# A change to a kernel

A Trainium2 kernel in Tile for eight cores. Each change is traced through the code before it is run; then its result is given, and at the end why.

## The inputs

From the reference program:

~~~python
kernel_name = 'mk_adj_preln_d4_adj_r2_574c8e'
~~~

The reference program's inputs, by name, type and shape, before any split over the cores:

~~~text
x: bfloat16 [4096, 128]
adj: bfloat16 [4096, 4096]
L0_gnn_W: bfloat16 [128, 128]
L0_gnn_a: bfloat16 [64]
L1_gnn_W_self: bfloat16 [128, 128]
L1_gnn_W_neigh: bfloat16 [128, 128]
L2_gnn_W_msg: bfloat16 [128, 128]
L2_gnn_b_msg: bfloat16 [128]
L2_gnn_W_ih: bfloat16 [384, 128]
L2_gnn_W_hh: bfloat16 [384, 128]
L2_gnn_b_ih: bfloat16 [384]
L2_gnn_b_hh: bfloat16 [384]
L3_gnn_embed: bfloat16 [128, 128]
L3_gnn_layer: bfloat16 [256, 128]
L3_gnn_embed_bias: bfloat16 [128]
L3_gnn_layer_bias: bfloat16 [128]
~~~

## The kernel

This version passes the check below. Parts that the changes do not touch are left out, as marked.

~~~python
import numpy as np
from concourse import bass, mybir
from concourse.masks import make_identity
BF = mybir.dt.bfloat16
F32 = mybir.dt.float32
A = mybir.AluOpType
F = mybir.ActivationFunctionType
X = mybir.AxisListType.X
ALL = [list(range(8))]
CORES = ("core_a", "core_b", "hbm")
LNEXP = "natural_log_exp_and_others"
TANH = "exp_and_others"
LN_EPS = 1e-5
SCALE = float(np.float32(1.0 / np.sqrt(32)))
EPS = 1e-7
MAXT = float(np.float32(1.0 - 1e-6))
MAXT2 = MAXT * MAXT
SCLIP = 40.0
WSAFE = (39.0 / SCALE) ** 2 / 128.0
TINY = 1e-30
def input_shard_spec():
    return {"x": (CORES, None), "adj": (CORES, None)}
class Order:
    def __init__(self):
        self.ops, self.last, self.readers, self.fill, self.base = [], {}, {}, [], 0.0
    def op(self, eng, dur, r, w, fn, lat=0.13, prio=None):
        i = len(self.ops)
        if prio is None:
            prio = self.base + (200.0 if eng == "T" else 0.0)
        deps = {}
        for k in r.split():
            if k in self.last:
                deps[self.last[k]] = True
            self.readers.setdefault(k, []).append(i)
        for k in w.split():
            for j in self.readers.get(k, []):
                if j != i:
                    deps.setdefault(j, self.ops[j][0] != eng)
            if k in self.last:
                deps.setdefault(self.last[k], self.ops[self.last[k]][0] != eng)
            self.readers[k] = []
            self.last[k] = i
        self.ops.append((eng, dur, fn, deps, lat, prio))
        return i
    def emit(self, filler, step):
        n = len(self.ops)
        succ = [[] for _ in range(n)]
        for i, o in enumerate(self.ops):
            for j, raw in o[3].items():
                succ[j].append((i, raw))
        path = [0.0] * n
        for i in range(n - 1, -1, -1):
            o = self.ops[i]
            path[i] = o[1] + max([path[s] + (o[4] if raw else 0.0) for s, raw in succ[i]], default=0.0)
        need = [len(o[3]) for o in self.ops]
        ready = [0.0] * n
        free, out, left = {}, [], n
        cand = [i for i in range(n) if need[i] == 0]
        done = {}
        while cand:
            best = None
            for i in cand:
                e = self.ops[i][0]
                t = max(ready[i], free.get(e, 0.0))
                key = (t, -(path[i] + self.ops[i][5]), i)
                if best is None or key < best:
                    best = key
            t, _, i = best
            e = self.ops[i][0]
            near = [(-(path[j] + self.ops[j][5]), j) for j in cand
                    if self.ops[j][0] == e and max(ready[j], free.get(e, 0.0)) < max(t + 0.5 * self.ops[i][1], t + 1e-6)]
            i = min(near)[1]
            t = max(ready[i], free.get(e, 0.0))
            eng, dur, fn, deps, lat, _ = self.ops[i]
            if eng == "T":
                for after, before, name in self.fill:
                    if (after is None or after in done) and before not in done:
                        f = max(free.get("T", 0.0), done.get(after, 0.0))
                        k = int((t - f - 0.05) / step)
                        if k > 0:
                            out.append((f, -1, lambda k=k, name=name: filler(name, k)))
                        break
            cand.remove(i)
            done[i] = t + dur
            out.append((t, i, fn))
            free[eng] = t + dur
            for s, raw in succ[i]:
                ready[s] = max(ready[s], t + dur + (lat if raw else 0.0))
                need[s] -= 1
                if need[s] == 0:
                    cand.append(s)
        out.sort(key=lambda o: (o[0], o[1]))
        for _, _, fn in out:
            if fn is not None:
                fn()
def kernel(tc, ins, outs):
    nc = tc.nc
    V, S, T, G = nc.vector, nc.scalar, nc.tensor, nc.gpsimd
# ... lines 99 to 101 left out
    with contextlib.ExitStack() as es:
# ... lines 103 to 106 left out
        def bank(tag, shape, dt=F32):
            return pp.tile(shape, dt, name=tag, tag=tag, bufs=1)
        def nextbank(kind, n, shape, dt):
            turn[kind] += 1
            return bank(f"{kind}{turn[kind] % n}", shape, dt)
        def big(shape, dt=F32):
            return nextbank("g", 4, shape, dt)
        def sm(shape, dt=F32):
            return nextbank("s", 2, shape, dt)
        def acc(a, shape):
            return bank(f"x{a}", shape)
        cnt = [0]
        def t_(shape, dt=F32, name="t"):
            cnt[0] += 1
            return cp.tile(shape, dt, name=f"{name}_{cnt[0]}")
        tabs = []
        def table(name, after=()):
            p = S.preload_act_table_set(name)
            for i in after:
                tc.add_manual_dep(p.ins, i.ins.name, mybir.DependencyInfo(
                    mybir.DependencyClass.NoSync, mybir.DependencyReason.DATA), reason="table order")
            tabs.append(p)
        def act(*args, **kw):
            i = S.activation(*args, **kw)
            tc.add_manual_dep(i.ins, tabs[-1].ins.name, mybir.DependencyInfo(
                mybir.DependencyClass.NoSync, mybir.DependencyReason.DATA), reason="table order")
            return i
        E = mybir.EngineType
# ... lines 135 to 141 left out
        def aload(r):
            nc.sync.dma_start(out=an[r], in_=adj[:, 512 * r:512 * r + 512].rearrange("(p k) j -> p k j", p=128))
# ... lines 144 to 152 left out
        ones2 = t_([2, 128], BF, "ones2")
# ... lines 154 to 156 left out
        onec = t_([128, 1], BF, "onec")
# ... lines 158 to 160 left out
        tiny = t_([128, 1], F32, "tiny")
        G.memset(tiny[:], TINY)
        PW = 142
        x0r = t_([128, 8, 4, PW], BF, "x0r")
        hr = [[t_([128, 8, 1, 128], BF, f"hr{l}{k}") for k in range(4)] for l in range(3)]
# ... lines 166 to 169 left out
        def bcast(dst, src, si):
            inc = cc.remote_dma_broadcast_einops(
                dst[:].rearrange("p r k f -> p r (k f)"), src.rearrange("p k f -> p (k f)"),
                remote_sem=cc.sems[si], repeat="R p f -> S p R f")
            cc.wait_inc(cc.sems[si], inc, acquire=[dst[:]])
        def nosync(i, ref):
            tc.add_manual_dep(i.ins, ref.ins.name, mybir.DependencyInfo(
                mybir.DependencyClass.NoSync, mybir.DependencyReason.DATA), reason="order")
            return i
        dum = t_([128, 256], BF, "dum")
        V.memset(dum[:], 0.5)
        def col(ap, n):
            return ap.rearrange("p (n o) -> p n o", o=1)
        def stats(xt, n):
            st = wk.tile([128, n, 6], F32, name="st")
            mv = wk.tile([128, n, 2], F32, name="mv")
            for k in range(n):
                V.bn_stats(st[:, k], xt[:, k])
            for k in range(n):
                V.bn_aggr(mv[:, k], st[:, k])
            return mv
        def centred(xt, mv, n, dt):
            xc = wk.tile([128, n, 128], dt, name="xc")
            for k in range(n):
                V.tensor_scalar(xc[:, k], xt[:, k], mv[:, k, 0:1], 0.0, A.subtract, A.max)
            return xc
        def rstd(mv, n):
            lv = wk.tile([128, n], F32, name="lv")
            act(lv[:], mv[:, :, 1], F.Ln, bias=epst[:])
            rs = wk.tile([128, n], F32, name="rs")
            return lv, rs, act(rs[:], lv[:], F.Exp, scale=-0.5)
        def transposed(h, n, dst, eng="v"):
            pt = sm([128, n, 128], BF)
            for k in range(n):
                T.transpose(pt[:, k], h[:, k], idb[:])
            if eng == "v":
                V.tensor_copy(dst[:], pt[:])
            else:
                S.copy(dst[:], pt[:])
# ... lines 209 to 262 left out
        def wload(name, shape, src):
            w = t_(shape, BF, name)
            nc.sync.dma_start(out=w[:], in_=src)
            return w
# ... lines 267 to 272 left out
        brow = t_([2, 512], BF, "brow")
# ... lines 274 to 284 left out
        at = [[ata[:, 4 * r + 2 * q:4 * r + 2 * q + 2] for q in range(2)] for r in range(8)]
        ac0 = [acc(a, [128, 2, 256]) for a in range(2)]
        def atrans(r):
            for q in range(2):
                pa = big([128, 2, 4, 128], BF)
                for jj in range(2):
                    for k in range(4):
                        T.transpose(pa[:, jj, k], an[r][:, k, 2 * q + jj::4], idb[:])
                if q == 0:
                    V.tensor_copy(at[r][q], pa[:].rearrange("p j k i -> p j (k i)"))
                else:
                    S.copy(at[r][q], pa[:].rearrange("p j k i -> p j (k i)"))
        def attend(r):
            for a in range(2):
                for jk in range(4):
                    for kk in range(2):
                        k = 2 * a + kk
                        T.matmul(ac0[a][:, kk, 0:133], at[r][jk // 2][:, jk % 2, 128 * k:128 * k + 128],
                                 x0r[:, r, jk, 0:133], start=(r == 0 and jk == 0 and kk == 0),
                                 stop=(r == 7 and jk == 3), skip_group_check=True)
        fp = sm([1, 4])
        T.matmul(fp[:], onec[:], wq[:], start=True, stop=True)
        fm = t_([1, 1], F32, "fm")
        V.tensor_reduce(fm[:], fp[:], X, A.max)
        flag = t_([1, 1], mybir.dt.int32, "flag")
        V.tensor_scalar(flag[:], fm[:], WSAFE, None, A.is_gt)
# ... lines 311 to 321 left out
        def true_max_attention():
            xg = x0r[:].rearrange("p r j f -> p (r j) f")
            re = cp.tile([128, 32, 4], F32, name="re")
            s32 = cp.tile([128, 32, 4], F32, name="s32")
            V.reciprocal(re[:], xg[:, :, 128:132])
            V.tensor_tensor(s32[:], xg[:, :, 134:138], xg[:, :, 138:142], A.add)
            mx = cp.tile([128, 8, 16], F32, name="mx")
            with tc.For_i(0, 8, 1) as r:
                sb = []
                for h in range(4):
                    sb.append(big([128, 4, 128])[:])
                    for jk in range(4):
                        for c in (134, 138):
                            T.matmul(sb[h][:, jk], x0r[:, bass.ds(r, 1), jk, c + h].broadcast_to([128, 128]), idb[:],
                                     start=(c == 134), stop=(c == 138))
                for k in range(4):
                    pen = cp.tile([128, 1, 512], F32, name="pen", tag="pen", bufs=1)
                    V.tensor_scalar(pen[:], ana[:, bass.ds(r, 1), k], 1e30, -1e30, A.mult, A.add)
                    for h in range(4):
                        tm = cp.tile([128, 4, 128], F32, name="tm", tag="tm", bufs=1)
                        V.tensor_tensor(tm[:], pen[:, 0].rearrange("p (q j) -> p j q", j=4), sb[h], A.add)
                        V.tensor_reduce(mx[:, bass.ds(r, 1), 4 * k + h], tm[:], mybir.AxisListType.XY, A.max)
            mi = cp.tile([128, 16], F32, name="mi")
            V.tensor_reduce(mi[:], mx[:].rearrange("p r c -> p c r"), X, A.max)
            mh = cp.tile([128, 2, 4, 4], BF, name="mh")
            V.tensor_copy(mh[:, 0], mi[:].rearrange("p (k h) -> p k h", k=4))
            V.tensor_tensor(mh[:, 1], mi[:].rearrange("p (k h) -> p k h", k=4), mh[:, 0], A.subtract)
            mb = cp.tile([128, 4, 512], F32, name="mb")
# ... lines 350 to 356 left out
            zero = cp.tile([128, 264], BF, name="zero")
            V.memset(zero[:], 0.0)
            xpx = cp.tile([128, 4, 33], BF, name="xpx")
            V.memset(xpx[:], 1.0)
            fa = [sm([128, 2, 4, 33]) for _ in range(2)]
            for a in range(2):
                T.matmul(fa[a][:].rearrange("p k h d -> p (k h d)"), zero[:, 0:128], zero[:], start=True, stop=True)
            with tc.For_i(0, 32, 1) as g:
                V.tensor_tensor(xpx[:, :, 0:32], xg[:, bass.ds(g, 1), 0:128].rearrange("p o (h d) -> p (o h) d", h=4),
                                re[:, bass.ds(g, 1)].rearrange("p o h -> p h o").broadcast_to([128, 4, 32]), A.mult)
                for h in range(4):
                    dd = cp.tile([128, 512], F32, name="dd", tag="dd", bufs=1)
                    V.tensor_scalar(dd[:], mb[:, h], s32[:, bass.ds(g, 1), h], -60.0 / SCALE, A.subtract, A.max)
                    pe = cp.tile([128, 512], BF, name="pe", tag="pe", bufs=1)
                    S.activation(pe[:], dd[:], F.Exp, scale=-SCALE)
                    pt = cp.tile([128, 512], BF, name="pt", tag="pt", bufs=1)
                    V.tensor_tensor(pt[:], pe[:], ata[:, bass.ds(g, 1)].rearrange("p o i -> p (o i)"), A.mult)
                    for k in range(4):
                        T.matmul(fa[k // 2][:, k % 2, h], pt[:, 128 * k:128 * k + 128], xpx[:, h],
                                 start=False, stop=True, skip_group_check=True)
            for a in range(2):
                rf = cp.tile([128, 2, 4], F32, name=f"rf{a}")
                V.reciprocal(rf[:], fa[a][:, :, :, 32])
                for kk in range(2):
                    tf = cp.tile([128, 4, 32], F32, name="tf", tag="tf", bufs=1)
# ... lines 382 to 389 left out
        rest.__enter__()
        od = Order()
        op = od.op
        TS, DS, AS = 0.2, 0.072, 0.097
        slots, marks = {}, {}
        def new(tag, shape, dt=F32):
            slots[tag] = bank(tag, shape, dt)
            return slots[tag]
        def filler(tag, n):
            if slots.get("fill") != tag:
                new(tag, [128, 512])
                slots["fill"] = tag
            for _ in range(n):
                T.matmul(slots[tag][:, 0:256], dum[:, 0:128], dum[:], start=True, stop=True, skip_group_check=True)
        def send(dst, src, si, r, w, dur=0.728):
            op("P", 0.06, r, w + "t", lambda: bcast(dst, src, si), lat=0.3)
            op("DMA", dur, w + "t", w, None, lat=0.9)
        def ln_relu(c, x, h, key, out):
            st, mv = t_([128, 6], F32, "st"), t_([128, 2], F32, "mv")
            lv, rs = t_([128, 1], F32, "lv"), t_([128, 1], F32, "rs")
            xc = t_([128, 128], BF, "xc")
            k = f"{out}_"
            op("D", 0.2, key, k + "st", lambda: V.bn_stats(st[:], x))
            op("D", 0.075, k + "st", k + "mv", lambda: V.bn_aggr(mv[:], st[:]))
            op("A", 0.19, k + "mv tab", k + "lv", lambda: S.activation(lv[:], mv[:, 1:2], F.Ln, bias=epst[:]))
            op("D", 0.196, key + " " + k + "mv", k + "xc",
               lambda: V.tensor_scalar(xc[:], x, mv[:, 0:1], 0.0, A.subtract, A.max))
            op("A", 0.094, k + "lv tab", k + "rs", lambda: S.activation(rs[:], lv[:], F.Exp, scale=-0.5))
            op("D", 0.163, k + "xc " + k + "rs", out, lambda: V.tensor_scalar(h, xc[:], rs[:], None, A.mult))
        def trans2(tag, src, dst, r, w, ev="A"):
            def go():
                pt = new(tag, [128, 2, 128], BF)
                for kk in range(2):
                    T.transpose(pt[:, kk], src[:, kk], idb[:])
            op("T", 0.15, r, "b" + tag, go, lat=TS)
            if ev == "A":
                op("A", 0.264, "b" + tag, w, lambda: S.copy(dst[:], slots[tag][:]))
            else:
                op("D", 0.198, "b" + tag, w, lambda: V.tensor_copy(dst[:], slots[tag][:]))
        def aggregate(l, a, k, tag, n, prio):
            for g in range(4):
                def go(g=g):
                    if n == 0 and g == 0:
                        new(tag, [128, 256])
                    for r in range(2 * g, 2 * g + 2):
                        T.matmul(slots[tag][:, 0:256], hr[l][k][:, r, 0], ata[:, 4 * r + k, 256 * a:256 * a + 256],
                                 start=(n == 0 and r == 0), stop=(n == 3 and r == 7), skip_group_check=True)
                i = op("T", 0.26, f"hr{l}{k}", "b" + tag, go, lat=TS, prio=prio)
                marks.setdefault(f"agg{l}{a}", i)
        op("T", 0.0, "", "bx0", None)
        op("T", 0.55, "", "bx1", None)
        x1 = [t_([128, 2, 128], F32, "x1") for _ in range(2)]
        h1 = [t_([128, 2, 128], BF, "h1") for _ in range(2)]
        rdeg = [t_([128, 2], F32, "rdeg") for _ in range(2)]
        def layer0(c):
            a, kk = c // 2, c % 2
            ac = ac0[a][:, kk]
            rd, t1 = t_([128, 4], F32, "rd"), t_([128, 128], F32, "t1")
            op("D", 0.09, f"bx{a}", f"rd{c}", lambda: V.reciprocal(rd[:], ac[:, 128:132]))
            op("D", 0.2, f"bx{a} rd{c}", f"t1{c}", lambda: V.tensor_tensor(
                t1[:].rearrange("p (h d) -> p h d", h=4), ac[:, 0:128].rearrange("p (h d) -> p h d", h=4),
                rd[:].rearrange("p (h o) -> p h o", o=1).broadcast_to([128, 4, 32]), A.mult))
            op("D", 0.263, f"t1{c}", f"x1{c}", lambda: V.scalar_tensor_tensor(
                x1[a][:, kk], t1[:], gate[:], xf[a][:, kk], A.mult, A.add))
            ln_relu(c, x1[a][:, kk], h1[a][:, kk], f"x1{c}", f"h1{c}")
            send(hr[0][c], h1[a][:, kk:kk + 1], 1 + c, f"h1{c}", f"hr0{c}")
        for c in range(4):
            layer0(c)
        wmsgt = t_([128, 128], BF, "wmsgt")
        wiht = t_([128, 3, 128], BF, "wiht")
        whht = t_([128, 3, 128], BF, "whht")
        brs = t_([2, 512], BF, "brs")
        bmf = t_([128, 1], F32, "bmf")
        def wtrans():
            pt = new("s0", [128, 7, 128], BF)
            T.transpose(pt[:, 0], wmsg[:], idb[:])
            for g in range(3):
                T.transpose(pt[:, 1 + (g + 1) % 3], wih[:, g], idb[:])
                T.transpose(pt[:, 4 + g], whh[:, g], idb[:])
        op("T", 0.5, "", "bs0", wtrans, lat=TS)
        op("D", 0.131, "bs0 h13", "wmsgt", lambda: V.tensor_copy(wmsgt[:], slots["s0"][:, 0]))
        op("D", 0.265, "bs0 h13", "wiht", lambda: V.tensor_copy(wiht[:], slots["s0"][:, 1:4]))
        op("D", 0.198, "bs0 h13", "whht", lambda: V.tensor_copy(whht[:, 0:2], slots["s0"][:, 4:6]))
        op("D", 0.131, "bs0 h13 whht", "whht",
           lambda: V.tensor_scalar(whht[:, 2], slots["s0"][:, 6], 0.5, None, A.mult))
        op("D", 0.169, "h13", "brs", lambda: V.tensor_copy(brs[:, 0:384], brow[:, 0:384]))
        op("D", 0.102, "h13 brs", "brs", lambda: V.tensor_scalar(brs[:, 384:512], brow[:, 384:512], 0.5, None, A.mult))
        op("D", 0.07, "h13", "bmf", lambda: V.tensor_copy(bmf[:], bmsg[:]))
        def sq_cat(wt, bb, name):
            c = t_([128, 130], BF, name)
            tmp, s1 = t_([128, 128], F32, name + "t"), t_([128, 1], F32, name + "s")
            op("P", 0.4, "h13", name, lambda: G.tensor_copy(c[:, 0:128], wt))
            op("P", 0.6, "h13", name + "t", lambda: G.tensor_tensor(tmp[:], wt, bb[:], A.mult))
            op("D", 0.2, name + "t", name + "s", lambda: V.tensor_reduce(s1[:], tmp[:], X, A.add))
            op("D", DS, name + "s " + name, name, lambda: V.tensor_copy(c[:, 128:129], s1[:]))
            op("D", DS, name + "s " + name, name, lambda: V.tensor_tensor(c[:, 129:130], s1[:], c[:, 128:129], A.subtract))
            return c
        ecat = sq_cat(emb[:], b1, "ecat")
        tcat = sq_cat(lay[:, 0], b2, "tcat")
        bcat = sq_cat(lay[:, 1], b2, "bcat")
        def norms(bb, name):
            tmp, s1 = t_([128, 128], F32, name + "t"), t_([128, 4], F32, name)
            op("P", 0.6, "h13", name + "t", lambda: G.tensor_tensor(tmp[:], bb[:], bb[:], A.mult))
            op("D", 0.2, name + "t", name, lambda: V.tensor_reduce(s1[:, 0:1], tmp[:], X, A.add))
            op("D", DS, name, name + "1", lambda: V.tensor_scalar(s1[:, 1:2], s1[:, 0:1], 1.0, None, A.add))
            op("D", DS, name, name + "2", lambda: V.tensor_scalar(s1[:, 2:3], s1[:, 0:1], -2.0, 2.0, A.mult, A.add))
            op("D", DS, name, name + "3", lambda: V.tensor_scalar(s1[:, 3:4], s1[:, 0:1], -4.0, 4.0, A.mult, A.add))
            return s1
        y1, y2 = norms(b1, "y1"), norms(b2, "y2")
        xs = [t_([128, 2, 128], F32, "xs") for _ in range(2)]
        for a in range(2):
            for k in range(4):
                aggregate(0, a, k, f"g{a}", k, 100.0 - 10.0 * a)
        def own1(a):
            ht = t_([128, 2, 128], BF, "ht1")
            trans2(f"s{a}", h1[a], ht, f"h1{2 * a} h1{2 * a + 1}", f"ht1{a}")
            def mm():
                ps = new(f"g{2 + a}", [128, 2, 128])
                for kk in range(2):
                    T.matmul(ps[:, kk], ht[:, kk], wself[:], start=True, stop=True)
            i = op("T", 0.15, f"ht1{a}", f"bg{2 + a}", mm, lat=TS)
            op("D", 0.335, f"bg{2 + a} x1{2 * a} x1{2 * a + 1}", f"xs{a}",
               lambda: V.tensor_tensor(xs[a][:], slots[f"g{2 + a}"][:], x1[a][:], A.add))
            op("D", DS, f"bx{a} h13", f"rg{a}", lambda: V.tensor_scalar(rdeg[a][:], ac0[a][:, :, 132], 1.0, None, A.max))
            op("D", DS, f"rg{a}", f"rdeg{a}", lambda: V.reciprocal(rdeg[a][:], rdeg[a][:]))
            return i
        owns = [own1(a) for a in range(2)]
        od.fill.append((None, owns[1], "g3"))
        x2 = [t_([128, 2, 128], F32, "x2") for _ in range(2)]
        h2 = [t_([128, 2, 128], BF, "h2") for _ in range(2)]
        xh = [t_([128, 2, 128], F32, "xh") for _ in range(2)]
        def rows1(a):
            ag = t_([128, 256], BF, "ag1")
            for kk in range(2):
                sl = slice(128 * kk, 128 * kk + 128)
                op("D", 0.198, f"bg{a}", f"ag1{a}{kk}", lambda sl=sl: V.tensor_copy(ag[:, sl], slots[f"g{a}"][:, sl]))
            def mm(kk):
                if kk == 0:
                    new("s0", [128, 2, 128])
                T.matmul(slots["s0"][:, kk], ag[:, 128 * kk:128 * kk + 128], wneigh[:], start=True, stop=True)
            for kk in range(2):
                c = 2 * a + kk
                marks[f"pq{a}"] = op("T", 0.08, f"ag1{a}{kk}", "bs0" if kk == 0 else f"pq{a}", lambda kk=kk: mm(kk), lat=TS)
                op("D", 0.263, ("bs0" if kk == 0 else f"bs0 pq{a}") + f" rdeg{a} xs{a}", f"x2{c}",
                   lambda kk=kk: V.scalar_tensor_tensor(x2[a][:, kk], slots["s0"][:, kk], rdeg[a][:, kk:kk + 1],
                                                        xs[a][:, kk], A.mult, A.add))
                ln_relu(c, x2[a][:, kk], h2[a][:, kk], f"x2{c}", f"h2{c}")
                send(hr[1][c], h2[a][:, kk:kk + 1], 5 + c, f"h2{c}", f"hr1{c}")
            op("P", 0.62, f"h2{2 * a} h2{2 * a + 1}", f"xh{a}",
               lambda: G.tensor_tensor(xh[a][:], x2[a][:], h2[a][:], A.add))
        for a in range(2):
            rows1(a)
        op("A", 1.283, "", "tab", lambda: S.preload_act_table_set(TANH))
        GK = ["g2", "g3", "g0", "g1"]
        def own2(a):
            ht = t_([128, 2, 128], BF, "ht2")
            trans2("s1", h2[a], ht, f"h2{2 * a} h2{2 * a + 1}", f"ht2{a}")
            for kk in range(2):
                tag = GK[2 * a + kk]
                def bias(tag=tag):
                    T.matmul(new(tag, [128, 512])[:], ones2[:], brs[:], start=True, stop=True)
                def mm(tag=tag, kk=kk):
                    T.matmul(slots[tag][:, 128:512], ht[:, kk], whht[:].rearrange("p g d -> p (g d)"),
                             start=False, stop=True, skip_group_check=True)
                op("T", 0.25, "brs", "b" + tag, bias, lat=TS)
                op("T", 0.2, f"ht2{a} whht", "b" + tag, mm, lat=TS)
        own2(0)
        for k in range(4):
            aggregate(1, 0, k, "x0", k, 80.0)
        own2(1)
        for k in range(4):
            aggregate(1, 1, k, "x1", k, 30.0)
        x3 = [t_([128, 2, 128], F32, "x3") for _ in range(2)]
        def gru(a):
            ag, mt = t_([128, 256], BF, "ag2"), t_([128, 2, 128], BF, "mt")
            trz, vv, uu = t_([128, 2, 256], BF, "trz"), t_([128, 2, 128], F32, "vv"), t_([128, 2, 128], F32, "uu")
            nn, bz, bh = t_([128, 2, 128], BF, "nn"), t_([128, 2, 128], BF, "bz"), t_([128, 2, 128], BF, "bh")
            xa, mm_ = t_([128, 2, 128], F32, "xa"), t_([128, 2, 128], BF, "mm")
            for kk in range(2):
                sl = slice(128 * kk, 128 * kk + 128)
                op("D", 0.198, f"bx{a}", f"ag2{a}{kk}", lambda sl=sl: V.tensor_copy(ag[:, sl], slots[f"x{a}"][:, sl]))
            def one(kk):
                tag, c, sl = GK[2 * a + kk], 2 * a + kk, slice(128 * kk, 128 * kk + 128)
                op("T", 0.06, f"ag2{a}{kk} wmsgt", f"bs{kk}",
                   lambda: T.matmul(new(f"s{kk}", [128, 128])[:], wmsgt[:], ag[:, sl], start=True, stop=True), lat=TS)
                if kk == 0:
                    op("D", 0.258, f"bs{kk} bmf", f"mt{c}",
                       lambda: V.tensor_scalar(mt[:, kk], slots[f"s{kk}"][:], bmf[:], 0.0, A.add, A.max))
                else:
                    op("A", 0.251, f"bs{kk} bmf", f"mt{c}",
                       lambda: S.activation(mt[:, kk], slots[f"s{kk}"][:], F.Relu, bias=bmf[:]))
                op("T", 0.25, f"mt{c} wiht", "b" + tag, lambda: T.matmul(
                    slots[tag][:, 0:384], mt[:, kk], wiht[:].rearrange("p g d -> p (g d)"), start=False, stop=True,
                    skip_group_check=True), lat=TS)
                op("A", 0.264, f"b{tag} tab", f"trz{c}",
                   lambda: S.activation(trz[:, kk], slots[tag][:, 128:384], F.Tanh, scale=0.5))
                op("D", 0.202, f"b{tag} trz{c}", f"uu{c}", lambda: V.scalar_tensor_tensor(
                    uu[:, kk], trz[:, kk, 0:128], 1.0, slots[tag][:, 384:512], A.add, A.mult))
                op("D", 0.202, f"b{tag} uu{c}", f"vv{c}",
                   lambda: V.tensor_tensor(vv[:, kk], uu[:, kk], slots[tag][:, 0:128], A.add))
                op("A", 0.19, f"vv{c} tab", f"nn{c}", lambda: S.activation(nn[:, kk], vv[:, kk], F.Tanh))
                op("D", 0.1, f"trz{c}", f"bz{c}",
                   lambda: V.tensor_scalar(bz[:, kk], trz[:, kk, 128:256], -0.5, 0.5, A.mult, A.add))
                op("P", 0.35, f"bz{c} h2{c}", f"bh{c}",
                   lambda: G.tensor_tensor(bh[:, kk], bz[:, kk], h2[a][:, kk], A.mult))
                op("P", 0.383, f"bh{c} xh{a}", f"xa{c}",
                   lambda: G.tensor_tensor(xa[:, kk], xh[a][:, kk], bh[:, kk], A.subtract))
                op("D", 0.135, f"bz{c} nn{c}", f"mm{c}",
                   lambda: V.tensor_tensor(mm_[:, kk], bz[:, kk], nn[:, kk], A.mult))
                op("D", 0.202, f"mm{c} xa{c}", f"x3{c}",
                   lambda: V.tensor_tensor(x3[a][:, kk], mm_[:, kk], xa[:, kk], A.add))
            for kk in range(2):
                one(kk)
        for a in range(2):
            gru(a)
        op("A", 1.283, "", "tab", lambda: S.preload_act_table_set(LNEXP))
        def sq2(shape=2, name="q"):
            return t_([128, shape] if isinstance(shape, int) else [128] + shape, F32, name)
        class Small:
            def __init__(self, p):
                self.p = p
            def k(self, names):
                return " ".join(self.p + n if not n.startswith("=") else n[1:] for n in names.split())
            def d(self, r, w, fn, dur=DS):
                op("D", dur, self.k(r), self.k(w), fn)
            def a(self, r, w, out, in_, f, dur=AS, **kw):
                op("A", dur, self.k(r) + " tab", self.k(w), lambda: S.activation(out, in_, f, **kw))
        def mobius(s, rn, dot, y, yk, e, w=2):
            d2, A0, A1 = sq2(w), sq2(w), sq2(w)
# ... lines 619 to 636 left out
        def early(a):
            s = Small(f"e{a}_")
            st, mv = t_([128, 2, 6], F32, "st3"), t_([128, 2, 2], F32, "mv3")
            z3, ht = t_([128, 2, 128], BF, "z3"), t_([128, 2, 128], BF, "ht3")
            lv, rv, rs = sq2(), sq2(), sq2()
            sz, su, ub = sq2(), sq2(), sq2()
            junk = [t_([128, 128], BF, "junk") for _ in range(4)]
            for kk in range(2):
# ... lines 645 to 647 left out
                op("D", 0.196, f"mv3{c} x3{c}", f"z3{c}", lambda kk=kk: V.tensor_scalar(
                    z3[:, kk], x3[a][:, kk], mv[:, kk, 0:1], 0.0, A.subtract, A.max))
            c0, c1 = f"{2 * a}", f"{2 * a + 1}"
            trans2("s0", z3, ht, f"z3{c0} z3{c1}", f"ht3{a}", "D")
            def mm():
                pu = new(f"x{a}", [128, 2, 256])
                for kk in range(2):
                    T.matmul(pu[:, kk, 0:130], ht[:, kk], ecat[:], start=True, stop=True)
            op("T", 0.2, f"ht3{a} ecat", f"bx{a}", mm, lat=TS)
            for kk in range(2):
                if a == 0:
                    op("D", 0.202, f"z3{kk}", f"sz{kk}", lambda kk=kk: V.scalar_tensor_tensor(
                        junk[kk][:], z3[:, kk], 1.0, z3[:, kk], A.mult, A.mult, accum_out=sz[:, kk:kk + 1]))
                    continue
                op("A", 0.29, f"z3{2 * a + kk}", f"sz{2 * a + kk}", lambda kk=kk: S.activation(
                    junk[kk][:], z3[:, kk], F.Square, accum_out=sz[:, kk:kk + 1]))
            op("A", 0.19, f"mv3{c0} mv3{c1} tab", s.k("lv"), lambda: S.activation(lv[:], mv[:, :, 1], F.Ln, bias=epst[:]))
            op("D", DS, f"mv3{c0} mv3{c1}", s.k("ve"), lambda: V.tensor_scalar(rs[:], mv[:, :, 1], LN_EPS, None, A.add))
            s.d("ve", "rv", lambda: V.reciprocal(rv[:], rs[:]), 0.094)
            pu = lambda: slots[f"x{a}"]
            for kk in range(2):
                op("A", 0.26, f"bx{a}", f"su{2 * a + kk}", lambda kk=kk: S.activation(
                    junk[2 + kk][:], pu()[:, kk, 0:128], F.Square, accum_out=su[:, kk:kk + 1]))
            op("D", DS, f"bx{a}", s.k("dot"), lambda: V.tensor_reduce(ub[:], pu()[:, :, 128:130], X, A.add))
            n2 = s3[:, 2 * a:2 * a + 2]
            op("D", DS, f"sz{c0} sz{c1} " + s.k("rv"), s.k("s3"), lambda: V.tensor_tensor(n2, sz[:], rv[:], A.mult))
            fc, lf, lm, n3, lc3, rsz, at3, al = sq2([2, 2]), sq2([2, 2]), sq2(), sq2(), sq2(), sq2(), sq2(), sq2()
            lz = sq2()
            s.d("s3", "fc", lambda: V.tensor_scalar(fc[:, 0], n2, EPS * EPS, MAXT2, A.max, A.min))
            s.d("s3 fc", "fd", lambda: V.tensor_scalar(fc[:, 1], n2, EPS * EPS, None, A.max))
            s.a("fc fd", "lf", lf[:], fc[:], F.Ln)
            s.a("fc", "lm", lm[:], fc[:, 0], F.Ln, scale=-1.0, bias=1.0)
            s.a("lf", "n3", n3[:], lf[:, 0], F.Exp, scale=0.5)
            s.a("n3", "lc3", lc3[:], n3[:], F.Ln, bias=1.0)
            s.d("lf lv", "lz", lambda: V.tensor_tensor(lz[:], lf[:, 1], lv[:], A.add))
            s.a("lz", "rsz", rsz[:], lz[:], F.Exp, scale=-0.5)
            s.d("lm lc3", "at3", lambda: V.scalar_tensor_tensor(at3[:], lm[:], -0.5, lc3[:], A.mult, A.add))
            s.d("at3 rsz", "al", lambda: V.scalar_tensor_tensor(al[:], at3[:], -2.0, rsz[:], A.mult, A.mult))
            lu, nu, rnu, ev, e = sq2(), sq2(), sq2(), sq2(), sq2()
            op("A", 0.19, f"su{c0} su{c1} tab", s.k("lu"), lambda: S.activation(lu[:], su[:], F.Ln, bias=tiny[:]))
            s.a("lu", "nu", nu[:], lu[:], F.Exp, scale=0.5)
            s.a("lu", "rn", rnu[:], lu[:], F.Exp, scale=-0.5)
# ... lines 690 to 698 left out
            s.d("p g", "pg", lambda: V.tensor_tensor(pg[:], p[:], g[:], A.mult))
            s.d("qq dc0", "dc", lambda: V.scalar_tensor_tensor(l4i[:, 3], qq[:], EPS, dc0[:], A.mult, A.max))
            s.d("qq pg =y1", "sg", lambda: V.scalar_tensor_tensor(sg[:], qq[:], y1[:, 0:1], pg[:], A.mult, A.add), 0.1)
            ey = sq2()
            s.d("e =y13", "ey", lambda: V.tensor_scalar(ey[:], e[:], y1[:, 3:4], None, A.mult))
            s.d("dc sg", "i0", lambda: V.scalar_tensor_tensor(l4i[:, 0], l4i[:, 3], EPS * EPS, sg[:], A.mult, A.max))
            s.d("dc i0", "i1", lambda: V.scalar_tensor_tensor(l4i[:, 1], l4i[:, 3], MAXT2, l4i[:, 0], A.mult, A.min))
            s.d("dc ey", "i2", lambda: V.scalar_tensor_tensor(l4i[:, 2], l4i[:, 3], 1.0 - MAXT2, ey[:], A.mult, A.max))
            s.a("dc i0 i1 i2", "l4", l4[:], l4i[:], F.Ln)
            bts, ovs = [], []
            for kk in range(2):
# ... lines 710 to 713 left out
                else:
                    op("P", 0.574, s.k("cb"), s.k(f"bt{kk}"),
                       lambda bt=bt, kk=kk: G.tensor_scalar(bt[:], b1[:], cb[:, kk:kk + 1], None, A.mult))
                op("D", 0.263, s.k(f"cu bt{kk} =bx{a}"), s.k(f"ov{kk}"),
                   lambda bt=bt, ov=ov, kk=kk: V.scalar_tensor_tensor(
                       ov[:], pu()[:, kk, 0:128], cu[:, kk:kk + 1], bt[:], A.mult, A.add))
                ovs.append(ov)
            ln2, lk, lo, no, lc, k1, kf0, kf = [sq2() for _ in range(8)]
            s.d("l4", "ln2", lambda: V.tensor_tensor(ln2[:], l4[:, 1], l4[:, 3], A.subtract))
            s.d("l4", "lk", lambda: V.tensor_tensor(lk[:], l4[:, 0], l4[:, 3], A.add))
            s.d("l4", "lo", lambda: V.tensor_tensor(lo[:], l4[:, 2], l4[:, 3], A.subtract))
            s.a("ln2", "no", no[:], ln2[:], F.Exp, scale=0.5)
            s.a("no", "lc", lc[:], no[:], F.Ln, bias=1.0)
            s.a("lk", "k1", k1[:], lk[:], F.Exp, scale=-0.5)
            s.d("lo lc", "kf0", lambda: V.scalar_tensor_tensor(kf0[:], lo[:], -0.5, lc[:], A.mult, A.add))
            s.d("kf0 k1", "kf", lambda: V.tensor_tensor(kf[:], kf0[:], k1[:], A.mult))
            for kk in range(2):
# ... lines 731 to 733 left out
                    op("D", 0.196, s.k(f"kf ov{kk}"), f"lh{c}", lambda lh=lh, kk=kk: V.tensor_scalar(
                        lh[:, 0], ovs[kk][:], kf[:, kk:kk + 1], None, A.mult))
                else:
                    op("A", 0.293, s.k(f"kf ov{kk}"), f"lh{c}", lambda lh=lh, kk=kk: S.activation(
                        lh[:, 0], ovs[kk][:], F.Copy, scale=kf[:, kk:kk + 1]))
                send(hr[2][c], lh[:], 9 + c, f"lh{c}", f"hr2{c}")
            s.a(f"lv =lh{c0} =lh{c1}", "rs", rs[:], lv[:], F.Exp, scale=-0.5)
            def mm2():
                pl = new("s1", [128, 2, 256])
                for kk in range(2):
                    T.matmul(pl[:, kk, 0:130], ht[:, kk], tcat[:], start=True, stop=True)
            marks[f"pl{a}"] = op("T", 0.2, f"ht3{a} tcat", "bs1", mm2, lat=TS)
            pcp = t_([128, 2, 130], F32, "pcp")
            pc, pb = pcs[:, 2 * a:2 * a + 2], ppb[:, 2 * a:2 * a + 2]
            for kk in range(2):
                op("A", 0.253, "bs1 " + s.k("rs"), s.k(f"pcp{kk}"), lambda kk=kk: S.activation(
                    pcp[:, kk], slots["s1"][:, kk, 0:130], F.Copy, scale=rs[:, kk:kk + 1]))
                op("A", 0.29, s.k(f"pcp{kk}"), s.k(f"pc{kk}"), lambda kk=kk: S.activation(
                    junk[kk][:], pcp[:, kk, 0:128], F.Square, accum_out=pc[:, kk:kk + 1]))
            s.d("pcp0 pcp1", "pb", lambda: V.tensor_reduce(pb, pcp[:, :, 128:130], X, A.add))
            pps.append(pcp)
        def post():
            s = Small("p_")
            n2, pc, pb = s3, pcs, ppb
            sa, sb, qb = sq2(4), sq2(4), sq2(4)
            wt = t_([128, 4, 128], F32, "wt")
            la, na, rna, ea, q, p, r, pr, t, dl, nn2 = [sq2(4) for _ in range(11)]
            pqs = [t_([128, 2, 130], F32, "pqs") for _ in range(2)]
            both = lambda n: " ".join(f"e{a}_{n}{kk}" for a in range(2) for kk in range(2))
            def half(a):
                tag = f"g{2 + a}"
                acc_ = lambda: slots[tag]
                pq = lambda: slots[f"s{a}"]
                sq, ag = t_([128, 256], BF, "sqa"), t_([128, 256], BF, "ag3")
                op("A", 0.27, "b" + tag, f"sqa{a}", lambda: S.activation(sq[:], acc_()[:, 0:256], F.Square))
                op("D", 0.33, "b" + tag, f"ag3{a}", lambda: V.tensor_copy(ag[:], acc_()[:, 0:256]))
                def mmn():
                    if a == 0:
                        new("g0", [128, 4])
                    for kk in range(2):
                        c = 2 * a + kk
                        T.matmul(slots["g0"][:, c:c + 1], sq[:, 128 * kk:128 * kk + 128], onec[:], start=True, stop=True)
                op("T", 0.1, f"sqa{a}", "bg0", mmn, lat=TS)
                def mmq():
                    pq = new(f"s{a}", [128, 2, 256])
                    for kk in range(2):
                        T.matmul(pq[:, kk, 0:130], ag[:, 128 * kk:128 * kk + 128], bcat[:], start=True, stop=True)
                op("T", 0.2, f"ag3{a}", f"bs{a}", mmq, lat=TS)
                op("A" if a == 0 else "D", 0.35, f"bs{a}", f"pq{a}", lambda: (S.copy if a == 0 else V.tensor_copy)(
                    pqs[a][:], pq()[:, :, 0:130]))
                for kk in range(2):
                    c = 2 * a + kk
                    j1, j2 = t_([128, 128], BF, "junk"), t_([128, 128], F32, "jn2")
                    op("A", 0.25, f"pq{a}", f"sa{c}", lambda kk=kk, c=c, j1=j1: S.activation(
                        j1[:], pqs[a][:, kk, 0:128], F.Square, accum_out=sa[:, c:c + 1]))
                    op("D", 0.263, f"pq{a} e{a}_pcp{kk}", f"sb{c}", lambda kk=kk, c=c, j2=j2: V.scalar_tensor_tensor(
                        j2[:], pqs[a][:, kk, 0:128], 2.0, pps[a][:, kk, 0:128], A.mult, A.mult, accum_out=sb[:, c:c + 1]))
                op("D", DS, f"pq{a}", f"qb{a}", lambda: V.tensor_reduce(
                    qb[:, 2 * a:2 * a + 2], pqs[a][:, :, 128:130], X, A.add))
            for a in range(2):
                half(a)
            op("A", 0.19, "bg0 tab", s.k("la"), lambda: S.activation(la[:], slots["g0"][:], F.Ln, bias=tiny[:]))
            s.a("la", "na", na[:], la[:], F.Exp, scale=0.5)
            s.a("la", "rna", rna[:], la[:], F.Exp, scale=-0.5)
            s.a("na", "ea", ea[:], na[:], F.Exp, scale=-2.0)
            s.d("ea", "aq", lambda: V.tensor_scalar(q[:], ea[:], 1.0, None, A.add))
            s.d("ea", "ap", lambda: V.tensor_scalar(p[:], ea[:], -1.0, 1.0, A.mult, A.add))
            s.d("aq", "ar", lambda: V.reciprocal(r[:], q[:]))
            s.d("ap rna", "apr", lambda: V.tensor_tensor(pr[:], p[:], rna[:], A.mult))
            s.d("ap ar", "at", lambda: V.tensor_tensor(t[:], p[:], r[:], A.mult))
            s.d("apr ar", "dl", lambda: V.tensor_tensor(dl[:], pr[:], r[:], A.mult))
            s.d("at", "an", lambda: V.tensor_tensor(nn2[:], t[:], t[:], A.mult))
            s.d("an =e0_s3 =e1_s3", "n2", lambda: V.tensor_tensor(nn2[:], nn2[:], n2[:], A.add))
            fc, l2, lm, nc_, lc, rnc, at, ga = sq2([2, 4]), sq2([2, 4]), sq2(4), sq2(4), sq2(4), sq2(4), sq2(4), sq2(4)
            s.d("n2", "f0", lambda: V.tensor_scalar(fc[:, 0], nn2[:], EPS * EPS, MAXT2, A.max, A.min))
            s.d("n2", "f1", lambda: V.tensor_scalar(fc[:, 1], nn2[:], EPS * EPS, None, A.max))
            s.a("f0 f1", "fl2", l2[:], fc[:], F.Ln)
            s.a("f0", "flm", lm[:], fc[:, 0], F.Ln, scale=-1.0, bias=1.0)
            s.a("fl2", "fn", nc_[:], l2[:, 0], F.Exp, scale=0.5)
            s.a("fn", "flc", lc[:], nc_[:], F.Ln, bias=1.0)
            s.a("fl2", "frn", rnc[:], l2[:, 1], F.Exp, scale=-0.5)
            s.d("flm flc", "fat", lambda: V.scalar_tensor_tensor(at[:], lm[:], -0.5, lc[:], A.mult, A.add))
# ... lines 816 to 819 left out
            s.d("w2 dl", "w3", lambda: V.tensor_tensor(w3[:], w2[:], dl[:], A.mult))
            op("D", DS, s.k("w3") + " " + both("pc"), s.k("w4"), lambda: V.tensor_tensor(w3[:], w3[:], pc[:], A.add))
            s.d("w4", "sw", lambda: V.tensor_scalar(sw[:], w3[:], 0.0, None, A.max))
            for c in range(4):
                a, kk = c // 2, c % 2
                op("D", 0.263, f"pq{a} e{a}_pcp{kk} " + s.k("dl"), f"wt{c}", lambda a=a, kk=kk, c=c: V.scalar_tensor_tensor(
                    wt[:, c], pqs[a][:, kk, 0:128], dl[:, c:c + 1], pps[a][:, kk, 0:128], A.mult, A.add))
# ... lines 827 to 829 left out
            lw, nw, rnw, ev, e = [sq2(4) for _ in range(5)]
            s.a("sw", "lw", lw[:], sw[:], F.Ln, dur=0.19, bias=tiny[:])
            s.a("lw", "nw", nw[:], lw[:], F.Exp, scale=0.5)
            s.a("lw", "rn", rnw[:], lw[:], F.Exp, scale=-0.5)
# ... lines 834 to 836 left out
            dc, rdc = sq2(4), sq2(4)
            s.d("qq dc0", "dc", lambda: V.scalar_tensor_tensor(dc[:], qq[:], EPS, dc0[:], A.mult, A.max))
            s.d("dc", "rdc", lambda: V.reciprocal(rdc[:], dc[:]))
            for a in range(2):
                od.base = 3.0 * (1 - a)
                x4 = t_([128, 2, 128], BF, "x4")
                for kk in range(2):
# ... lines 844 to 849 left out
                        op("P", 0.574, s.k("cb"), f"tb{c}", lambda bt=bt, c=c: G.tensor_scalar(
                            bt[:], b2[:], cb[:, c:c + 1], None, A.mult))
                    op("D", 0.263, s.k("cu") + f" wt{c} tb{c}", f"ov{c}", lambda bt=bt, ov=ov, c=c: V.scalar_tensor_tensor(
                        ov[:], wt[:, c], cu[:, c:c + 1], bt[:], A.mult, A.add))
                    op("D", 0.263, s.k("rdc") + f" ov{c} x3{c}", f"x4{c}", lambda a=a, ov=ov, x4=x4, kk=kk, c=c:
                       V.scalar_tensor_tensor(x4[:, kk], ov[:], rdc[:, c:c + 1], x3[a][:, kk], A.mult, A.add))
                send(hr[3][a], x4[:], 13 + a, f"x4{2 * a} x4{2 * a + 1}", f"hr3{a}", 1.456)
                op("Q", 1.6, f"hr3{a}", f"out{a}", lambda a=a: nc.sync.dma_start(
                    out=out.rearrange("(r p k) d -> p r k d", p=128, k=4)[:, :, 2 * a:2 * a + 2], in_=hr[3][a][:]))
        for a in range(2):
            od.base = 1.0 * (1 - a)
            early(a)
        od.base = 0.0
        for a in range(2):
            for k in range(4):
                aggregate(2, a, k, f"g{2 + a}", k, 50.0 * (1 - a))
        od.fill.append((marks["pq0"], marks["agg11"], "x1"))
        od.fill.append((marks["pl0"], marks["agg21"], "g3"))
        post()
        od.emit(filler, 0.25)
        rest.__exit__(None, None, None)
~~~

## The check

Each version is built for the chip and then run in the instruction-level simulator with its race detector on. The run must end, and the outputs must be finite and agree with the reference within bounds. A version can fail by a data race, a semaphore race, a deadlock, NaN or inf, wrong values, a read of memory that it has not written, or a refusal by the build. The simulator fills memory that was never written with NaN and refuses most reads of bytes that still belong to an earlier tile. Tile gives a tile its slot at its first write; tiles of one tag take their slots in the order in which the code first writes them, while other ready work may be reordered; a deadlock over slots is found when the kernel is built. The race detector takes semaphore waits and drains, with what follows from them, as order. Queue order serves between TensorE's matmuls and transposes, except in the row-tile case below; on another engine it does not order a compute instruction's write after an earlier compute instruction's read, whatever the distance. It also counts as data races, when nothing orders them, two engines on one PSUM bank and 32-partition quadrant, reads included; two matmuls from different row tiles of one tiling mode into one bank and quadrant; and two Pool instructions in which different Q7 cores both read or both write the same 16 partitions, the cores being counted from each operand's start partition. A wait on an engine's compute instruction covers its earlier compute instructions. Most reads of SBUF or PSUM bytes last written under another tensor's name are refused, padding included.

## Change 1, to the kernel above

~~~diff
--- before.py
+++ after.py
@@ -403,7 +403,7 @@
                 T.matmul(slots[tag][:, 0:256], dum[:, 0:128], dum[:], start=True, stop=True, skip_group_check=True)
         def send(dst, src, si, r, w, dur=0.728):
             op("P", 0.06, r, w + "t", lambda: bcast(dst, src, si), lat=0.3)
-            op("DMA", dur, w + "t", w, None, lat=0.9)
+            op("DMA", dur, w + "t", w, None, lat=0.42)
         def ln_relu(c, x, h, key, out):
             st, mv = t_([128, 6], F32, "st"), t_([128, 2], F32, "mv")
             lv, rs = t_([128, 1], F32, "lv"), t_([128, 1], F32, "rs")
@@ -430,11 +430,11 @@
             for g in range(4):
                 def go(g=g):
                     if n == 0 and g == 0:
-                        new(tag, [128, 256])
+                        new(tag, [128, 512])
                     for r in range(2 * g, 2 * g + 2):
                         T.matmul(slots[tag][:, 0:256], hr[l][k][:, r, 0], ata[:, 4 * r + k, 256 * a:256 * a + 256],
                                  start=(n == 0 and r == 0), stop=(n == 3 and r == 7), skip_group_check=True)
-                i = op("T", 0.26, f"hr{l}{k}", "b" + tag, go, lat=TS, prio=prio)
+                i = op("T", 0.265, f"hr{l}{k}", "b" + tag, go, lat=TS, prio=prio)
                 marks.setdefault(f"agg{l}{a}", i)
         op("T", 0.0, "", "bx0", None)
         op("T", 0.55, "", "bx1", None)
@@ -455,10 +455,19 @@
             send(hr[0][c], h1[a][:, kk:kk + 1], 1 + c, f"h1{c}", f"hr0{c}")
         for c in range(4):
             layer0(c)
+        for a in range(2):
+            op("D", DS, f"bx{a}", f"rg{a}",
+               lambda a=a: V.tensor_scalar(rdeg[a][:], ac0[a][:, :, 132], 1.0, None, A.max))
+        GK = ["g0", "g1", "g2", "g3"]
+        brs = t_([2, 512], BF, "brs")
+        op("P", 0.3, "", "brs", lambda: G.tensor_copy(brs[:, 0:384], brow[:, 0:384]))
+        op("P", 0.15, "brs", "brs", lambda: G.tensor_scalar(brs[:, 384:512], brow[:, 384:512], 0.5, None, A.mult))
+        for tag in GK:
+            op("T", 0.3, "brs", "b" + tag, lambda tag=tag: T.matmul(
+                new(tag, [128, 512])[:], ones2[:], brs[:], start=True, stop=True), lat=TS)
         wmsgt = t_([128, 128], BF, "wmsgt")
         wiht = t_([128, 3, 128], BF, "wiht")
         whht = t_([128, 3, 128], BF, "whht")
-        brs = t_([2, 512], BF, "brs")
         bmf = t_([128, 1], F32, "bmf")
         def wtrans():
             pt = new("s0", [128, 7, 128], BF)
@@ -472,8 +481,6 @@
         op("D", 0.198, "bs0 h13", "whht", lambda: V.tensor_copy(whht[:, 0:2], slots["s0"][:, 4:6]))
         op("D", 0.131, "bs0 h13 whht", "whht",
            lambda: V.tensor_scalar(whht[:, 2], slots["s0"][:, 6], 0.5, None, A.mult))
-        op("D", 0.169, "h13", "brs", lambda: V.tensor_copy(brs[:, 0:384], brow[:, 0:384]))
-        op("D", 0.102, "h13 brs", "brs", lambda: V.tensor_scalar(brs[:, 384:512], brow[:, 384:512], 0.5, None, A.mult))
         op("D", 0.07, "h13", "bmf", lambda: V.tensor_copy(bmf[:], bmsg[:]))
         def sq_cat(wt, bb, name):
             c = t_([128, 130], BF, name)
@@ -499,22 +506,21 @@
         xs = [t_([128, 2, 128], F32, "xs") for _ in range(2)]
         for a in range(2):
             for k in range(4):
-                aggregate(0, a, k, f"g{a}", k, 100.0 - 10.0 * a)
+                aggregate(0, a, k, f"x{a}", k, 100.0 - 10.0 * a)
         def own1(a):
             ht = t_([128, 2, 128], BF, "ht1")
-            trans2(f"s{a}", h1[a], ht, f"h1{2 * a} h1{2 * a + 1}", f"ht1{a}")
+            trans2(f"s{1 - a}", h1[a], ht, f"h1{2 * a} h1{2 * a + 1}", f"ht1{a}")
             def mm():
-                ps = new(f"g{2 + a}", [128, 2, 128])
+                ps = new(f"s{1 - a}", [128, 2, 128])
                 for kk in range(2):
                     T.matmul(ps[:, kk], ht[:, kk], wself[:], start=True, stop=True)
-            i = op("T", 0.15, f"ht1{a}", f"bg{2 + a}", mm, lat=TS)
-            op("D", 0.335, f"bg{2 + a} x1{2 * a} x1{2 * a + 1}", f"xs{a}",
-               lambda: V.tensor_tensor(xs[a][:], slots[f"g{2 + a}"][:], x1[a][:], A.add))
-            op("D", DS, f"bx{a} h13", f"rg{a}", lambda: V.tensor_scalar(rdeg[a][:], ac0[a][:, :, 132], 1.0, None, A.max))
+            i = op("T", 0.15, f"ht1{a}", f"bs{1 - a}", mm, lat=TS)
+            op("D", 0.335, f"bs{1 - a} x1{2 * a} x1{2 * a + 1}", f"xs{a}",
+               lambda: V.tensor_tensor(xs[a][:], slots[f"s{1 - a}"][:], x1[a][:], A.add))
             op("D", DS, f"rg{a}", f"rdeg{a}", lambda: V.reciprocal(rdeg[a][:], rdeg[a][:]))
             return i
         owns = [own1(a) for a in range(2)]
-        od.fill.append((None, owns[1], "g3"))
+        od.fill.append((None, owns[0] - 2, "s1"))
         x2 = [t_([128, 2, 128], F32, "x2") for _ in range(2)]
         h2 = [t_([128, 2, 128], BF, "h2") for _ in range(2)]
         xh = [t_([128, 2, 128], F32, "xh") for _ in range(2)]
@@ -522,7 +528,7 @@
             ag = t_([128, 256], BF, "ag1")
             for kk in range(2):
                 sl = slice(128 * kk, 128 * kk + 128)
-                op("D", 0.198, f"bg{a}", f"ag1{a}{kk}", lambda sl=sl: V.tensor_copy(ag[:, sl], slots[f"g{a}"][:, sl]))
+                op("D", 0.198, f"bx{a}", f"ag1{a}{kk}", lambda sl=sl: V.tensor_copy(ag[:, sl], slots[f"x{a}"][:, sl]))
             def mm(kk):
                 if kk == 0:
                     new("s0", [128, 2, 128])
@@ -540,19 +546,15 @@
         for a in range(2):
             rows1(a)
         op("A", 1.283, "", "tab", lambda: S.preload_act_table_set(TANH))
-        GK = ["g2", "g3", "g0", "g1"]
         def own2(a):
             ht = t_([128, 2, 128], BF, "ht2")
             trans2("s1", h2[a], ht, f"h2{2 * a} h2{2 * a + 1}", f"ht2{a}")
             for kk in range(2):
                 tag = GK[2 * a + kk]
-                def bias(tag=tag):
-                    T.matmul(new(tag, [128, 512])[:], ones2[:], brs[:], start=True, stop=True)
                 def mm(tag=tag, kk=kk):
                     T.matmul(slots[tag][:, 128:512], ht[:, kk], whht[:].rearrange("p g d -> p (g d)"),
                              start=False, stop=True, skip_group_check=True)
-                op("T", 0.25, "brs", "b" + tag, bias, lat=TS)
-                op("T", 0.2, f"ht2{a} whht", "b" + tag, mm, lat=TS)
+                op("T", 0.25, f"ht2{a} whht", "b" + tag, mm, lat=TS)
         own2(0)
         for k in range(4):
             aggregate(1, 0, k, "x0", k, 80.0)
@@ -761,7 +763,7 @@
             pqs = [t_([128, 2, 130], F32, "pqs") for _ in range(2)]
             both = lambda n: " ".join(f"e{a}_{n}{kk}" for a in range(2) for kk in range(2))
             def half(a):
-                tag = f"g{2 + a}"
+                tag = f"g{a}"
                 acc_ = lambda: slots[tag]
                 pq = lambda: slots[f"s{a}"]
                 sq, ag = t_([128, 256], BF, "sqa"), t_([128, 256], BF, "ag3")
@@ -769,11 +771,11 @@
                 op("D", 0.33, "b" + tag, f"ag3{a}", lambda: V.tensor_copy(ag[:], acc_()[:, 0:256]))
                 def mmn():
                     if a == 0:
-                        new("g0", [128, 4])
+                        new("g2", [128, 4])
                     for kk in range(2):
                         c = 2 * a + kk
-                        T.matmul(slots["g0"][:, c:c + 1], sq[:, 128 * kk:128 * kk + 128], onec[:], start=True, stop=True)
-                op("T", 0.1, f"sqa{a}", "bg0", mmn, lat=TS)
+                        T.matmul(slots["g2"][:, c:c + 1], sq[:, 128 * kk:128 * kk + 128], onec[:], start=True, stop=True)
+                op("T", 0.1, f"sqa{a}", "bg2", mmn, lat=TS)
                 def mmq():
                     pq = new(f"s{a}", [128, 2, 256])
                     for kk in range(2):
@@ -792,7 +794,7 @@
                     qb[:, 2 * a:2 * a + 2], pqs[a][:, :, 128:130], X, A.add))
             for a in range(2):
                 half(a)
-            op("A", 0.19, "bg0 tab", s.k("la"), lambda: S.activation(la[:], slots["g0"][:], F.Ln, bias=tiny[:]))
+            op("A", 0.19, "bg2 tab", s.k("la"), lambda: S.activation(la[:], slots["g2"][:], F.Ln, bias=tiny[:]))
             s.a("la", "na", na[:], la[:], F.Exp, scale=0.5)
             s.a("la", "rna", rna[:], la[:], F.Exp, scale=-0.5)
             s.a("na", "ea", ea[:], na[:], F.Exp, scale=-2.0)
@@ -862,9 +864,8 @@
         od.base = 0.0
         for a in range(2):
             for k in range(4):
-                aggregate(2, a, k, f"g{2 + a}", k, 50.0 * (1 - a))
-        od.fill.append((marks["pq0"], marks["agg11"], "x1"))
-        od.fill.append((marks["pl0"], marks["agg21"], "g3"))
+                aggregate(2, a, k, f"g{a}", k, 50.0 * (1 - a))
+        od.fill.append((marks["pl0"], marks["agg21"], "g1"))
         post()
         od.emit(filler, 0.25)
         rest.__exit__(None, None, None)
~~~

### Trace

1. The diff, hunk by hunk.
 - `send`: modelled DMA latency goes from 0.9 to 0.42, which is scheduling data only.
 - `aggregate`: the tile becomes `[128, 512]` F32 and the duration 0.265.
 - After `layer0`: the `rg{a}` op moves up. `GK` becomes g0..g3. `brs` is built on Pool, and four bias matmuls write g0..g3.
 - The old DVE `brs` writes are removed.
 - Layer 0 aggregation moves from g0/g1 to x0/x1. `own1` moves from s{a} and g{2+a} to s{1-a} only. The first filler moves from g3 to s1 and ends at `owns[0] - 2`.
 - `rows1` reads x{a}.
 - `own2` loses its bias matmuls.
 - `post` reads g{a} and puts its norms in g2. Layer 2 aggregation goes to g{a}. The x1 filler is dropped and the last one goes to g1.

2. Tile size. 512 F32 values are 2048 bytes, exactly one bank. Matmuls write and `ag1`/`ag2`/`ag3`/`sqa` read only columns 0:256, so the unwritten half is never touched. This closes.

3. Are `ac0[0]` and `ac0[1]` still read after x0/x1 are reissued? Their printed readers are the reciprocal and `t1` in `layer0` and the `rg` op. All use key `bx{a}`, and all are registered before `aggregate(0, a, 0, "x0"/"x1")`, whose write of `bx{a}` takes dependencies on every reader in `self.readers`. With the old position of `rg` in `own1`, the read would have been registered after the write. The move prevents that. The later `V.reciprocal(rdeg...)` reads SBUF only. The `rg` op's lambda binds `a=a`.

4. x0 across its users: layer 0 aggregate, `ag10{kk}` (key `bx0`), layer 1 aggregate (new tile at n=0, g=0), `ag20{kk}`, then the `early` matmul. Each new tile waits for the earlier readers through the key. The sixteen ops of one aggregate chain on the same key, so k=0, g=0 with `start` at r=0 is first and k=3, r=7 is last. The start clears x0 once and the other 31 matmuls accumulate.

5. `brs` on Pool. Both operands are SBUF BF16 on partitions 0 and 1, all within core 0's partitions, so no two cores share a range. Columns 0:384 and 384:512 together cover all 512 columns the bias matmul reads. Key `brs` puts both before the matmuls, and Tile adds the real waits. The writes of `brow` are in left-out lines, but its tile is created earlier and the same bytes were read before; dropping `h13` removes only a modelled delay. This closes as far as printed.

6. Do the biases survive in g0..g3 until `own2`? Printed g users between: aggregate 0 is now on x, `own1` on s, the filler on s1. So nothing reissues a g tag. Bias writes 0:512 with `start=True`; `own2` adds 128:512 with `start=False`; `one` adds 0:384 with `start=False`. The Trainium skill's PSUM page says such matmuls add where the bit is set, and no other start touches these banks. For c=0..3 the tags are g0, g1, g2, g3 in both `own2` and `gru`. The sum matches the old one.

7. Earlier `big` tiles held g0..g3 in `atrans`. Their copies are issued before `od.emit`, so the release of each slot depends only on earlier work. No slot cycle is visible.

8. Filler on s1. `own1(0)` registers transpose, copy, matmul, so `owns[0] - 2` is the transpose into s1. Filler is emitted at f below the time of the TensorE op that triggers it, and only while that transpose is not done. The transpose then takes a new s1 tile. No earlier ordered op uses s1. The fillers before it can only overwrite their own tile.

9. `own1(0)`: transpose writes s1, ACT copies, the matmul takes a new s1, `xs0` reads it; key `bs1` orders all four. `own1(1)` does the same in s0, after the readers of `wtrans` through `bs0`. The `wtrans` tile is 7*128*2 = 1792 bytes, one bank. Those readers need only `h13`, so no cycle arises.

10. Can `mm(1)` in `rows1` be emitted before `mm(0)` creates the s0 tile? The kk=1 op writes `pq{a}`, not `bs0`, so only modelled time orders them. For a=0, `mm(0)` now also waits for `xs1`. Count from the end of `h13`: latency 0.13, four weight evacuations 0.73, latency 0.13, transpose 0.15+0.2, copy 0.264+0.13, matmul 0.15+0.2, `xs1` 0.335+0.13, about 2.5 us plus contention.

11. The other side: send 0.13+0.06+0.3, DMA 0.728+0.42, about 1.64; four aggregate ops 1.06+0.2 give 2.9; `ag100` and `ag101` add 0.4 and 0.13, about 3.4. `mm(1)` cannot be ready before that, so `xs1` has roughly 1 us of slack. Both chains of `xs1` lead to the critical path, so its priority is high, and TensorE time spent on it delays the aggregates as well. The order very likely holds. For a=1, `ag11{kk}` come about four aggregate ops later, as `x20` and `x21` finish. The margin is estimated, not proved.

12. `post`. Layer 2 aggregate a writes g{a}: readers `trz`, `uu`, `vv` of c=0 and c=1 are on `bg0`/`bg1`. `mmn` a=0 takes a new g2 behind the c=2 readers on `bg2`; a=1 chains on it; `la` reads columns 0:4, all written (c = 0, 1 then 2, 3). The few left-out `post` lines are not judged.

13. Filler on g1 runs after `pl0` and before `agg21`. `pl0` needs `ht30`, hence `z31`, `x31`, `mm1`, `nn1`, `vv1`, so all reads of the c=1 gate tile in g1 are over. `agg21` then makes its own tile.

14. PSUM tags remain g0..g3, s0, s1, x0, x1: eight banks. SBUF does not grow in any noted way.

15. Weighing. The riskiest new access is the reuse of x0/x1 over `ac0`, closed by the `rg` op being registered with `bx{a}` before `aggregate`. The remaining doubt is the time-only order of `mm(0)` and `mm(1)` in s0. The forecast is a pass.

Verdict before the run: it passes the check (chance of passing: 83 in 100).

### Result

The version passed the check.

## Why change 1 passed

A near version deadlocked:

~~~text
concourse.bass_interp.DeadlockException: Deadlock detected!
Tile x0_1160 (needed by I-1161, InstMatmult from kernel.py::435) is waiting for a slot of tag 'x0' (without tag= or offset=, a tile's tag is its name) of pool 'ps' (bufs=1); all of that tag's slots are held by x0_268.
If the tiles on a line above must be live at the same time, raise bufs= for their tag or give some of them another tag.
Core 0, ins I-1162, InstMatmult from kernel.py::435 deadlocked waiting for instruction I-1161, InstMatmult from kernel.py::435 to start in instruction I-1162
[cut]
~~~

From that version to this one:

~~~diff
--- before.py
+++ after.py
@@ -456,4 +456,7 @@
         for c in range(4):
             layer0(c)
+        for a in range(2):
+            op("D", DS, f"bx{a}", f"rg{a}",
+               lambda a=a: V.tensor_scalar(rdeg[a][:], ac0[a][:, :, 132], 1.0, None, A.max))
         GK = ["g0", "g1", "g2", "g3"]
         brs = t_([2, 512], BF, "brs")
@@ -515,5 +518,4 @@
             op("D", 0.335, f"bs{1 - a} x1{2 * a} x1{2 * a + 1}", f"xs{a}",
                lambda: V.tensor_tensor(xs[a][:], slots[f"s{1 - a}"][:], x1[a][:], A.add))
-            op("D", DS, f"bx{a} h13", f"rg{a}", lambda: V.tensor_scalar(rdeg[a][:], ac0[a][:, :, 132], 1.0, None, A.max))
             op("D", DS, f"rg{a}", f"rdeg{a}", lambda: V.reciprocal(rdeg[a][:], rdeg[a][:]))
             return i
~~~

The easiest place to break was the reuse of banks `x0` and `x1`, which hold `ac0[0]` and `ac0[1]`, for the layer 0 aggregate. Its first op runs `new(tag, [128, 512])` on a pool tag with `bufs=1`, so every read of `ac0[a]` should be emitted before it.

`Order.op` enforces this only for reads registered earlier: a write of `bx{a}` depends on `self.readers` at that moment. Here the reciprocal and `t1` in `layer0`, and now `rg{a}`, are all registered before `aggregate(0, a, k, f"x{a}", ...)`.

The near version kept `rg{a}` inside `own1`, after the aggregates. It took its dependency from `self.last["bx0"]`, the last aggregate op, so the read of `ac0[0][:, :, 132]` was emitted after the new tile's matmuls. The message says that `x0_1160` waits for tag `x0`, held by `x0_268`. That holder is `ac0[0]`, kept live by this late read: the two versions differ only in the place, keys and lambda of the `rg{a}` op, and the deadlock is gone once it is registered before the aggregates. The next matmul, I-1162, waits behind I-1161.

The deciding rule, one slot per tag held until its tile's last access, comes from `bufs=1` in the code and from the message. No chip run is shown.

The trace in hindsight. The forecast was right, and step 3 decided it: the `rg` read is registered before the aggregate's write of `bx{a}`, and "The move prevents that" matches the near version's deadlock.

Step 9 is false in "Those readers need only `h13`": all four need `bs0` and `h13`, and the last also `whht`. No cycle follows.

Recounted, step 10 gives 2.54 and step 11 gives 3.42, so a margin of about 0.9 stands before contention. The pass settles that `mm(0)` and `mm(1)` held their order in this build; another set of durations is not run.

Steps 5, 7 and 12 leaned partly on left-out lines, and the a=1 part of step 11 was an estimate.

To carry over. When a hand-ordered kernel gives a `bufs=1` PSUM tag to a new tile earlier than before, check that every read of the old tile is registered before the op that first writes the new one, including small reads placed in a later helper.
